# A change to a kernel

A Trainium2 kernel in raw Bass. Each change is traced through the code before it is run; then its result is given, and at the end why.

## The inputs

From the reference program:

~~~python
kernel_name = 'mk_flamingo_gated_d1_seqx_r4_3c7e83'
~~~

The reference program's inputs, by name, type and shape:

~~~text
x: float32 [16, 512, 256]
ctx_1024: float32 [16, 1601, 256]
g_xattn: float32 [1]
g_ffn: float32 [1]
L0_xattn_Wq: float32 [256, 256]
L0_xattn_bq: float32 [256]
L0_xattn_Wk: float32 [256, 256]
L0_xattn_bk: float32 [256]
L0_xattn_Wv: float32 [256, 256]
L0_xattn_bv: float32 [256]
L0_xattn_Wo: float32 [256, 256]
L0_xattn_bo: float32 [256]
L0_ffn_gw1: float32 [64, 256]
L0_ffn_gb1: float32 [64]
L0_ffn_gw2: float32 [8, 64]
L0_ffn_gb2: float32 [8]
L0_ffn_qWm: float32 [256, 256]
L0_ffn_qU: float32 [8, 256, 16]
L0_ffn_qS: float32 [8, 16]
L0_ffn_qV: float32 [8, 16, 256]
L0_ffn_qb: float32 [256]
L0_ffn_kWm: float32 [256, 256]
L0_ffn_kU: float32 [8, 256, 16]
L0_ffn_kS: float32 [8, 16]
L0_ffn_kV: float32 [8, 16, 256]
L0_ffn_kb: float32 [256]
L0_ffn_vWm: float32 [256, 256]
L0_ffn_vU: float32 [8, 256, 16]
L0_ffn_vS: float32 [8, 16]
L0_ffn_vV: float32 [8, 16, 256]
L0_ffn_vb: float32 [256]
L0_ffn_oWm: float32 [256, 256]
L0_ffn_oU: float32 [8, 256, 16]
L0_ffn_oS: float32 [8, 16]
L0_ffn_oV: float32 [8, 16, 256]
L0_ffn_ob: float32 [256]
~~~

## The kernel

This version passes the check below. Parts that the changes do not touch are left out, as marked.

~~~python
from contextlib import ExitStack
import concourse.bass as bass
from concourse import mybir
F32 = mybir.dt.float32
BF16 = mybir.dt.bfloat16
ALU = mybir.AluOpType
ACT = mybir.ActivationFunctionType
AX = mybir.AxisListType
B, T, C = 16, 512, 256
KEYS = 1601
H, D = 16, 16
G, J = 4, 4
QT = T // 128
CC = C // 128
EX, RANK, GH = 8, 16, 64
VW = D + 1
VPAD = J * VW + 32 - VW
EPS = 1e-5
QSCALE = float(D) ** -0.5
TERMS = [(0, 0), (0, 1), (1, 0), (1, 1), (0, 2), (2, 0)]
# ... lines 21 to 62 stand in the diff
        self.cross = cross
        self.keys = KEYS if cross else T
        self.nk = -(-self.keys // 128)
        self.kr = [min(128, self.keys - 128 * k) for k in range(self.nk)]
        self.nc = -(-self.keys // 512)
        self.cw = [min(512, self.keys - 512 * c) for c in range(self.nc)]
        self.k_tiles = [("K", c, m) for c in range(self.nc) for m in ((0, 1) if self.cw[c] > 256 else (2,))]
# ... lines 70 to 107 stand in the diff
                here[g * n + i].append(op)
            here[g * n + final].append(("MS", (g + 1) % G))
            here[g * n + m_at].append(("M", (g + 1) % G))
        self.early = []
        for g in range(G):
            window = [i % (G * n) for i in range(g * n + final, (g + 1) * n + final)]
            mx = self.maxima((g + 2) % G)
            ops = [op for i in window for op in here[i]] + mx
# ... lines 116 to 118 left out
            for i in window:
# ... lines 120 to 122 left out
                while mx and vector * until <= work * tensor:
                    here[i].append(mx.pop(0))
                    tensor += self.tensor_cost(here[i][-1])
                    vector += self.vector_cost(here[i][-1])
                    if g == G - 1 and i >= G * n - (n - final):
                        self.early.append(here[i][-1])
                tensor += 2 * T
# ... lines 130 to 143 stand in the diff
                    out.append(("PV", (s - 1) % (G * self.nk)))
# ... lines 145 to 165 stand in the diff
    tiles, jobs = st.tiles, st.jobs
    NT = J * NK
    STEPS = G * NK
    LAST_V = ("V", len(st.v_jobs) - 1)
    LAST_K = {c: [k for k in st.k_tiles if k[1] == c][-1] for c in range(NC)}
    ctx = ExitStack()
    with ctx:
        def sb(name, shape, dt=F32):
            return ctx.enter_context(nc.sbuf_tensor(f"{tag}_{name}", shape, dt))
        def sem(name):
            return sems.enter_context(nc.semaphore(f"{tag}_{name}"))
        ring = [ctx.enter_context(nc.psum_tensor(f"{tag}_ring{i}", [128, 2, 512], F32)) for i in range(2)]
        tile = [ctx.enter_context(nc.psum_tensor(f"{tag}_tile{i}", [128, 512], F32)) for i in range(3)]
        heads = ctx.enter_context(nc.psum_tensor(f"{tag}_heads", [128, 512], F32))
        xt = sb("xt", [128, QT, C])
        xT = sb("xT", [128, CC, T])
# ... lines 182 to 185 left out
        rest = sb("rest", [128, CC, 512])
        parts = [sb(f"parts{i}", [128, 3, CC, 512], BF16) for i in range(2)]
        kst = sb("kst", [128, G, J, st.keys], BF16)
        qst = sb("qst", [128, G, J, T], BF16)
# ... lines 190 to 196 left out
        stats = sb("stats", [128, QT, 6])
# ... lines 198 to 202 left out
        mxp = sb("mxp", [128, 2 * QT, 2, NC])
# ... lines 204 to 227 left out
            coef = sb("coef", [128, 4])
# ... lines 229 to 238 left out
            lg = sb("lg", [1, EX])
# ... lines 240 to 242 left out
            pick = sb("pick", [1, 2, EX])
            gates = sb("gates", [1, 2, EX])
# ... lines 245 to 247 left out
        pool_past, sp_past, dve_past, pe_past = (sem(f"{e}_past") for e in ("pool", "sp", "dve", "pe"))
# ... lines 249 to 252 left out
        x_loaded = sem("x_loaded")
# ... lines 254 to 256 left out
        parts_out = [sem(f"parts_out{i}") for i in range(2)]
# ... lines 258 to 261 left out
        tile_done = sem("tile_done")
# ... lines 263 to 269 left out
        split = sem("split")
# ... lines 271 to 281 left out
        x_rows = x_in.rearrange("b (p t) c -> b p t c", t=QT)
# ... lines 283 to 290 left out
        def flags(b):
            known = isinstance(b, int)
            return not (known and b == 0), not (known and b == B - 1), not (known and b >= B - 2)
# ... lines 294 to 299 left out
        def _(sp):
# ... lines 301 to 311 left out
            sp.dma_start(xt[:], x_rows[0]).then_inc(x_loaded, 16)
            if cross:
                sp.dma_start(cT[:], ctxT[0].rearrange("(c p) k -> p c k", p=128)).then_inc(ctx_loaded, 16)
            for dst, src in loads:
                sp.dma_start(dst, src).then_inc(w_loaded, 16)
            qd, kd = stacks
            def write_parts(b, c):
# ... lines 319 to 333 stand in the diff
                    sp.wait_ge(parts_out[buffer], b * per_batch + here)
                    sp.sem_inc(sp_past, 1)
            def stacks_read(b):
                for g in range(G):
                    sp.wait_ge(fill_done[g], b * (FILL_DMAS * 16))
                    sp.sem_inc(sp_past, 1)
            def fill(b, g):
                if not (isinstance(b, int) and b == 0):
                    sp.wait_ge(tile_full, last_score(b, g) + 1)
                for stack, src in ((qst, qd), (kst, kd)):
                    sp.dma_start(stack[0:96, g, 0:2, :], src[2 * g].rearrange("s d h n -> (s d) h n"))\
                        .then_inc(fill_done[g], 16)
                    sp.dma_start(stack[64:128, g, 2:4, :], src[2 * g + 1, 0:4].rearrange("s d h n -> (s d) h n"))\
                        .then_inc(fill_done[g], 16)
# ... lines 348 to 358 stand in the diff
            parts_in_dram(0)
            for g in range(3):
# ... lines 361 to 366 stand in the diff
                        sp.sem_inc(sp_past, 1)
                    sp.dma_start(xres[:], x_rows[b - 1]).then_inc(xres_loaded, 16)
                if prep and cross:
                    sp.wait_ge(ring_free, jobs.before(b, LAST_V) + 1)
# ... lines 371 to 380 stand in the diff
                        write_parts(b + 1, -1)
                if post:
                    sp.wait_ge(ring_free, jobs.at(b, ("O", 1)) + 1)
                    sp.sem_inc(sp_past, 1)
                    sp.dma_start(out_rows[b - 1], xo[:]).then_inc(stored, 16)
                if prep:
# ... lines 387 to 391 left out
            over_batches(sp, body)
            sp.wait_ge(ring_free, jobs.at(B - 1, ("O", 1)) + 1)
            sp.dma_start(xres[:], x_rows[B - 1]).then_inc(xres_loaded, 16)
            sp.wait_ge(ring_free, jobs.at("tail", ("O", 1)) + 1)
            sp.dma_start(out_rows[B - 1], xo[:]).then_inc(stored, 16)
            sp.wait_ge(stored, 16 * B)
# ... lines 398 to 404 stand in the diff
            def job(where, b, op):
                slot, kind = ring[jobs.slot(where, op)], op[0]
                slot_free(where, jobs, op, ring_free, ("W", 2) if kind == "V" and not cross else None)
# ... lines 408 to 417 stand in the diff
                        mm = pe.transpose(slot[:, 0, 128 * qt:128 * qt + 128], hsb[:, 128 * qt:128 * qt + 128], ident[:])
                elif kind == "O":
                    pe.wait_ge(tile_done, tiles.at(where, ("aT", 1)) + 1)
                    if not cross:
                        pe.wait_ge(wo_kept, b + 1)
                    for i in range(2):
                        qt = 2 * op[1] + i
                        for c in range(CC):
                            mm = pe.matmul(slot[:, 0, 256 * i:256 * i + 256], attnT[:, c, 128 * qt:128 * qt + 128],
                                           wT["o"][:, c, :], start=(c == 0), stop=(c == CC - 1))
                elif kind == "V":
# ... lines 429 to 431 left out
                    for i, kt in enumerate(range(k0, k1)):
                        for c in range(CC):
                            mm = pe.matmul(slot[0:KR[kt], i // 2, 256 * (i % 2):256 * (i % 2) + 256],
                                           cT[:, c, 128 * kt:128 * kt + KR[kt]], wT["v"][:, c, :],
                                           start=(c == 0), stop=(c == CC - 1))
                elif kind == "lg":
                    pe.wait_ge(tile_done, tiles.at(where, ("h",)) + 1)
                    pe.sem_inc(pe_past, 1)
                    mm = pe.matmul(slot[0:1, 0, 0:EX], hid[:], gw2[:], start=True, stop=True)
                elif kind == "W":
                    pe.wait_ge(uc_ready, b + 1)
                    for c in range(CC):
                        mm = pe.matmul(slot[:, 0, 256 * c:256 * c + 256], vw[:, op[1], 128 * c:128 * c + 128],
                                       uc[:, op[1], :], start=True, stop=True)
                mm.then_inc(ring_full, 1)
# ... lines 447 to 453 stand in the diff
                        pe.wait_ge(tile_done, tiles.at("prologue", ("M", 0)) + 1)
                    rows = KROWS[j // 2]
                    mm = pe.matmul(bank[0:KR[kt], :], kst[0:rows, g, j, 128 * kt:128 * kt + KR[kt]],
                                   qst[0:rows, g, j, :], start=True, stop=True)
                elif kind == "M":
                    pe.wait_ge(m_step, b * (5 * G) + 5 * (op[1] + 1))
                    for i in range(2 * QT):
                        mm = pe.transpose(bank[:, 64 * i:64 * i + 64].bitcast(BF16), mparts[:, i, :], identb[:])
                elif kind in ("xT", "aT"):
                    if kind == "xT":
                        pe.wait_ge(xhat_ready, b + 1)
                    else:
                        pe.wait_ge(ring_free, jobs.at(where, ("OT", G - 1)) + 1)
                    src, c = (xt if kind == "xT" else attn), op[1]
# ... lines 468 to 473 stand in the diff
                    for c in range(CC):
                        mm = pe.matmul(bank[:, :], wT["q"][:, c, 128 * m:128 * m + 128], xT[:, c, :],
                                       start=(c == 0), stop=(c == CC - 1))
                elif kind == "K":
                    _, k, which = op
                    if cross:
                        pe.wait_ge(ctx_loaded, b * 16 + 16)
                    else:
                        pe.wait_ge(ring_free, jobs.at(where, ("W", 1)) + 1)
                    for m in ((0, 1) if which == 2 else (which,)):
                        out = bank[:, CW[k] * m:CW[k] * (m + 1)] if which == 2 else bank[:, 0:CW[k]]
                        for c in range(CC):
                            mm = pe.matmul(out, wT["k"][:, c, 128 * m:128 * m + 128],
                                           cT[:, c, 512 * k:512 * k + CW[k]], start=(c == 0), stop=(c == CC - 1))
                elif kind == "h":
                    for c in range(CC):
                        mm = pe.matmul(bank[0:GH, 0:1], gw1[:, c, :], pooled[:, c:c + 1],
                                       start=(c == 0), stop=(c == CC - 1))
                elif kind == "gb":
                    pe.wait_ge(gate_step, b * GATE_STEPS + 15)
                    mm = pe.matmul(bank[:, 0:EX], ones[:], gates[:, 1, :], start=True, stop=True)
                mm.then_inc(tile_full, 1)
            def pv_step(b, s, exps):
                g, kt = divmod(s, NK)
                pe.wait_ge(tile_done, exps + 1)
                if kt == 0:
                    pe.wait_ge(v_packed, b * G + g + 1)
                    if not (isinstance(b, int) and b == 0 and g == 0):
                        pe.wait_ge(heads_copied, b * G + g)
                for j in range(J):
                    mm = pe.matmul(heads[32 * j:32 * j + 32, :], vp[g % 2][0:KR[kt], kt, VW * j:VW * j + 32],
                                   prob[s % NPROB][0:KR[kt], j, :], start=(kt == 0), stop=(kt == NK - 1))
                mm.then_inc(pv_done, 1)
            pe.wait_ge(w_loaded, 16 * n_weights)
# ... lines 508 to 519 stand in the diff
                        one(b, st.batch_of(b, op), op)
                    elif op[1] < STEPS - 1:
                        pv_step(b, op[1], tiles.at(b, ("S", *divmod(op[1], NK), J - 1)))
# ... lines 523 to 530 stand in the diff
            act.wait_ge(w_loaded, 16 * n_weights)
            act.activation(gate[:], gate[:], ACT.Tanh).then_inc(gate_tanh, 1)
            act.wait_ge(const_dve, CONST_DVE)
            act.wait_ge(const_pool, CONST_POOL)
            def tile_use(where, b, op):
                bank, kind = tile[tiles.slot(where, op)], op[0]
                if kind == "S":
                    _, g, kt, j = op
                    s = g * NK + kt
                    if j == 0 and not (isinstance(b, int) and b == 0 and s < NPROB):
                        act.wait_ge(pv_done, b * STEPS + s - NPROB + 1)
                    act.wait_ge(tile_full, tiles.at(where, op) + 1)
                    done = act.activation(prob[s % NPROB][0:KR[kt], j, :], bank[0:KR[kt], :], ACT.Exp)
                    done.then_inc(tile_done, 1)
                    return
                if kind == "Q" or kind == "K":
                    c = op[1]
                    if kind == "K" and c >= 2:
                        act.wait_ge(split, b * st.splits + 4 + 4 * (c - 2) + 2)
                    elif not (isinstance(b, int) and b == 0):
                        act.wait_ge(split, b * st.splits)
                act.wait_ge(tile_full, tiles.at(where, op) + 1)
                if kind == "M":
# ... lines 554 to 556 left out
                    done = act.activation(qst[96:99, g, 0:2, :], seen[96:99], ACT.Copy)
                elif kind == "aT":
                    done = act.activation(attnT[:, op[1], :], bank[:, :], ACT.Copy)
                elif kind == "xT" and cross:
                    done = act.activation(xT[:, op[1], :], bank[:, :], ACT.Copy)
                elif kind == "xT":
                    done = act.activation(xT[:, op[1], :], bank[:, :], ACT.Copy, accum_out=pooled[:, op[1]:op[1] + 1])
                elif kind == "Q":
                    m = op[1]
                    done = act.activation(qf[:, m, :], bank[:, :], ACT.Identity, bias=bq[:, m:m + 1], scale=QSCALE)
                elif kind == "K":
                    _, c, which = op
                    for m in ((0, 1) if which == 2 else (which,)):
                        src = bank[:, CW[c] * m:CW[c] * (m + 1)] if which == 2 else bank[:, 0:CW[c]]
                        done = act.activation(kf[c % 2][:, m, 0:CW[c]], src, ACT.Identity, bias=bk[:, m:m + 1])
                elif kind == "h":
                    done = act.activation(hid[:], bank[0:GH, 0:1], ACT.Relu, bias=gb1[:], scale=1.0 / T)
                elif kind == "gb":
                    done = act.activation(gsb[:], bank[:, 0:EX], ACT.Copy)
                done.then_inc(tile_done, 1)
            def copy_heads(b, g, last_ot):
                act.wait_ge(pv_done, b * STEPS + (g + 1) * NK)
# ... lines 579 to 591 stand in the diff
                    elif op[0] == "HC":
                        g = op[1]
# ... lines 594 to 600 stand in the diff
            dve.memset(vs[:], 0.0).then_inc(const_dve, 1)
            dve.memset(vp[0][:], 1.0).then_inc(const_dve, 1)
            dve.memset(vp[1][:], 1.0).then_inc(const_dve, 1)
            dve.memset(mparts[:], 0.0).then_inc(const_dve, 1)
            dve.wait_ge(const_pool, CONST_POOL)
# ... lines 606 to 616 left out
            def layernorm_stats(b):
                dve.wait_ge(x_loaded, b * 16 + 16)
                if not isinstance(b, int) or b > 0:
                    dve.wait_ge(xhat_ready, b)
                for qt in range(QT):
                    last = dve.bn_stats(stats[:, qt, :], xt[:, qt, :])
                last.then_inc(stats_step, 1)
                dve.wait_ge(stats_step, b + 1)
                dve.sem_inc(dve_past, 1)
                for qt in range(QT):
                    last = dve.bn_aggr(mv[:, qt, :], stats[:, qt, :])
                last.then_inc(stats_done, 1)
            def job(where, b, op):
                slot, kind = ring[jobs.slot(where, op)], op[0]
# ... lines 631 to 633 left out
                if kind == "V" and op[1] == 0 and not (isinstance(b, int) and b == 0):
                    dve.wait_ge(v_packed, b * G)
                if kind == "O":
                    dve.wait_ge(xb_ready, b + 1)
                    if not (isinstance(b, int) and b == 0):
                        dve.wait_ge(stored, b * 16)
                if kind == "W" and op[1] == 3 and not (isinstance(b, int) and b == 0):
                    dve.wait_ge(wo_kept, b)
# ... lines 642 to 648 stand in the diff
                    dve.reciprocal(rden[:], seen[:, :, :, D]).then_inc(den_ready, 1)
                    dve.wait_ge(den_ready, b * G + g + 1)
                    done = dve.tensor_tensor(
                        attn[:, :, D * J * g:D * J * (g + 1)].rearrange("p q (j d) -> p q j d", j=J),
                        seen[:, :, :, 0:D], rden[:].unsqueeze(3).broadcast_to([128, QT, J, D]), ALU.mult)
                elif kind == "O":
                    i = 2 * op[1]
                    done = dve.tensor_tensor(xo[:, i:i + 2, :].rearrange("p q c -> p (q c)"),
                                             xres[:, i:i + 2, :].rearrange("p q c -> p (q c)"), slot[:, 0, :], ALU.add)
                elif kind == "V":
                    k0, k1 = st.v_jobs[op[1]]
                    kr = KR[k1 - 1]
                    done = dve.tensor_tensor(
# ... lines 662 to 664 left out
                elif kind == "lg":
                    done = dve.tensor_tensor(lg[:], gb2[:], slot[0:1, 0, 0:EX], ALU.add)
                elif kind == "W":
                    i = op[1]
                    done = dve.tensor_tensor(wall[:, i].rearrange("p c n -> p (c n)"),
                                             wm[:, i].rearrange("p c n -> p (c n)"), slot[:, 0, :], ALU.add)
                done.then_inc(ring_free, 1)
                if kind == "lg":
                    choose(b, n)
            def max_parts(b, g, maxima):
                k = b * (5 * G) + 5 * g
                at = lambda part: mparts[:, :, 32 + part:128:64]
                dve.wait_ge(ring_free, maxima + 1)
                dve.tensor_reduce(negm[:], mxp[:], AX.X, ALU.max, negate=True).then_inc(m_step, 1)
                dve.wait_ge(m_step, k + 1)
                dve.tensor_copy(at(0), negm[:]).then_inc(m_step, 1)
                dve.wait_ge(m_step, k + 2)
                dve.tensor_tensor(mrest[:], negm[:], at(0), ALU.subtract).then_inc(m_step, 1)
                dve.wait_ge(m_step, k + 3)
                dve.tensor_copy(at(1), mrest[:]).then_inc(m_step, 1)
                dve.wait_ge(m_step, k + 4)
                dve.tensor_tensor(at(2), mrest[:], at(1), ALU.subtract).then_inc(m_step, 1)
                dve.wait_ge(m_step, k + 5)
            def coefficients(b, gates_copied):
                k = b * GATE_STEPS + 15
                dve.wait_ge(tile_done, gates_copied + 1)
                dve.tensor_tensor(gsel[:], onehot[:], gsb[:], ALU.mult).then_inc(gate_step, 1)
                dve.wait_ge(gate_step, k + 1)
                dve.tensor_reduce(csum[:], gsel[:], AX.X, ALU.add).then_inc(gate_step, 1)
                dve.wait_ge(gate_step, k + 2)
                dve.tensor_scalar(coef[:], sv[:], csum[:], None, ALU.mult).then_inc(gate_step, 1)
            def choose(b, n):
                k = [b * GATE_STEPS]
                def done(op):
# ... lines 699 to 711 left out
                dve.wait_ge(gate_exp, b + 1)
                done(dve.tensor_scalar(top[:, 6:7], top[:, 5:6], 1.0, None, ALU.add))
                done(dve.reciprocal(top[:, 7:8], top[:, 6:7]))
                done(dve.tensor_scalar(gates[:, 0, :], pick[:, 1, :], top[:, 5:6], None, ALU.mult))
                done(dve.tensor_tensor(gates[:, 0, :], gates[:, 0, :], pick[:, 0, :], ALU.add))
# ... lines 717 to 741 stand in the diff
            pool.memset(ident[:], 0.0).then_inc(const_pool, 1)
            pool.wait_ge(const_pool, 1)
            pool.affine_select(out=ident[:], in_=ident[:], compare_op=ALU.not_equal, fill=1.0, base=0,
                               pattern=[[-1, 128]], channel_multiplier=1).then_inc(const_pool, 1)
            pool.wait_ge(const_pool, 2)
            pool.memset(kst[96:128, :, 0:2, :], 1.0).then_inc(const_pool, 1)
            pool.wait_ge(const_pool, 3)
            pool.memset(kst[32:64, :, 2:4, :], 0.0).then_inc(const_pool, 1)
            pool.wait_ge(const_pool, 4)
            pool.memset(qst[32:64, :, 2:4, :], 0.0).then_inc(const_pool, 1)
            pool.wait_ge(const_pool, 5)
            pool.memset(kst[32:35, :, 2:4, :], 1.0).then_inc(const_pool, 1)
# ... lines 754 to 773 left out
            def layernorm(b):
                k = b * 3
                pool.wait_ge(stats_done, b + 1)
                pool.sem_inc(pool_past, 1)
                pool.tensor_scalar(veps[:], mv[:, :, 1], EPS, None, ALU.add).then_inc(ln_step, 1)
                pool.tensor_scalar(nmean[:], mv[:, :, 0], -1.0, None, ALU.mult).then_inc(ln_step, 1)
                pool.wait_ge(ln_step, k + 2)
                pool.sem_inc(pool_past, 1)
                pool.tensor_tensor(rstd[:], veps[:], nhalf[:], ALU.pow).then_inc(ln_step, 1)
                pool.wait_ge(ln_step, k + 3)
                pool.sem_inc(pool_past, 1)
                for qt in range(QT):
                    last = pool.tensor_scalar(xt[:, qt, :], xt[:, qt, :], nmean[:, qt:qt + 1], rstd[:, qt:qt + 1],
                                              ALU.add, ALU.mult)
                last.then_inc(xhat_ready, 1)
            def split_parts(b, c, number):
                src, made = (qf[:], ("Q", 1)) if c < 0 else (kf[c % 2][:, :, 0:CW[c]], LAST_K[c])
                buffer, here, per_batch = parts_written(c)
                out = parts[buffer][:, :, :, 0:src.shape[2]]
                n = b * st.splits + 4 * (c + 1)
                if c >= 1 or not (isinstance(b, int) and b == 0):
                    pool.wait_ge(parts_out[buffer], b * per_batch + here - len(TERMS) * 16)
                    pool.sem_inc(pool_past, 1)
                pool.wait_ge(tile_done, number(made) + 1)
                pool.sem_inc(pool_past, 1)
                r = rest[:, :, 0:src.shape[2]]
                pool.tensor_copy(out[:, 0], src).then_inc(split, 1)
                pool.wait_ge(split, n + 1)
                pool.sem_inc(pool_past, 1)
                pool.tensor_tensor(r, src, out[:, 0], ALU.subtract).then_inc(split, 1)
                pool.wait_ge(split, n + 2)
                pool.sem_inc(pool_past, 1)
                pool.tensor_copy(out[:, 1], r).then_inc(split, 1)
                pool.wait_ge(split, n + 3)
                pool.sem_inc(pool_past, 1)
                pool.tensor_tensor(out[:, 2], r, out[:, 1], ALU.subtract).then_inc(split, 1)
                pool.wait_ge(split, n + 4)
                pool.sem_inc(pool_past, 1)
            def pack_v(b, g, number):
                if number is not None:
                    pool.wait_ge(ring_free, number(LAST_V) + 1)
                    pool.sem_inc(pool_past, 1)
                if not (isinstance(b, int) and b == 0 and g < 2):
                    pool.wait_ge(pv_done, b * STEPS + (g - 1) * NK)
                    pool.sem_inc(pool_past, 1)
                for j in range(J):
                    last = pool.tensor_copy(vp[g % 2][:, :, VW * j:VW * j + D],
                                            vs[:, :, D * (J * g + j):D * (J * g + j + 1)])
                last.then_inc(v_packed, 1)
            def residual(b):
                pool.wait_ge(xres_loaded, b * 16 + 16)
                pool.sem_inc(pool_past, 1)
                for qt in range(QT):
                    last = pool.tensor_tensor(xres[:, qt, :], xres[:, qt, :], bo[:], ALU.add)
                last.then_inc(xb_ready, 1)
            def gate_exponential(b):
                pool.wait_ge(gate_step, b * GATE_STEPS + 10)
                pool.sem_inc(pool_past, 1)
                pool.tensor_tensor(top[:, 5:6], euler[:], top[:, 4:5], ALU.pow).then_inc(gate_exp, 1)
            def scale_u(b):
                pool.wait_ge(gate_step, b * GATE_STEPS + 18)
                pool.sem_inc(pool_past, 1)
                for i in range(4):
                    last = pool.tensor_scalar(uc[:, i, :], uT[:, i, :], coef[:, i:i + 1], None, ALU.mult)
                last.then_inc(uc_ready, 1)
            def keep_wo(b, number):
                pool.wait_ge(ring_free, number + 1)
                pool.sem_inc(pool_past, 1)
                pool.tensor_copy(wT["o"][:], wall[:, 3]).then_inc(wo_kept, 1)
# ... lines 843 to 855 stand in the diff
                job_here = lambda op: jobs.at(b, op)
                if post:
                    residual(b - 1)
                pack_v(b, 1, None)
# ... lines 860 to 888 stand in the diff
    def parts(name, n):
        return nc.dram_tensor(name, (2 * G, len(TERMS), D, 2, n), BF16, kind="Internal").ap()
    with ExitStack() as sems:
        run_stage(nc, Stage(True), sems, x, y, ctxT, wx, (parts("cross_q", T), parts("cross_k", KEYS)), "cross")
        run_stage(nc, Stage(False), sems, y, out, None, we, (parts("expert_q", T), parts("expert_k", T)), "expert")
# ... lines 894 to 933 left out
~~~

## The check

Each version is built for the chip and then run in the instruction-level simulator with its race detector on. The run must end, and the outputs must be finite and agree with the reference within bounds. A version can fail by a data race, a semaphore race, a deadlock, NaN or inf, wrong values, a read of memory that it has not written, or a refusal by the build. The simulator fills memory that was never written with NaN and refuses most reads of bytes that still belong to an earlier tile.

## Change 1, to the kernel above

~~~diff
--- before.py
+++ after.py
@@ -21,42 +21,39 @@
 MROW = [96, 32]
 KROWS = [99, 128]
 FILL_DMAS = 6
-TAIL_JOBS = [("OT", G - 1), ("O", 0), ("O", 1)]
-TAIL_TILES = [("aT", 0), ("aT", 1)]
 NPROB = 4
 class Ring:
-    def __init__(self, depth, prologue, plans, members, tail):
+    def __init__(self, depth, plans, members):
         pick = lambda ops: {op: n for n, op in enumerate(op for op in ops if op[0] in members)}
         self.depth = depth
         self.loc = {kind: pick(ops) for kind, ops in plans.items()}
-        self.loc["prologue"] = pick(prologue)
-        self.loc["tail"] = {op: n for n, op in enumerate(tail)}
-        self.n_pro = len(self.loc["prologue"])
         self.per_iter = len(self.loc["mid"])
         assert self.per_iter % depth == 0
     def base(self, b):
+        size = {kind: len(uses) for kind, uses in self.loc.items()}
+        start = size["opening"] + size["prologue"]
+        if isinstance(b, str):
+            return {"opening": 0, "prologue": size["opening"]}[b] if b != "tail" else self.base(B - 1) + size["last"]
         if isinstance(b, int) and b == 0:
-            return self.n_pro
-        return b * self.per_iter + (self.n_pro + len(self.loc["first"]) - self.per_iter)
-    def end(self):
-        return self.base(B - 1) + len(self.loc["last"])
-    def context(self, b):
-        if isinstance(b, str):
-            return (0 if b == "prologue" else self.end()), self.loc[b]
-        return self.base(b), self.loc[kind_of(b)]
+            return start
+        if isinstance(b, int) and b == B - 1:
+            return self.base(B - 2) + size["nearly"]
+        return b * self.per_iter + (start + size["first"] - self.per_iter)
+    def uses(self, b):
+        return self.loc[kind_of(b)]
     def at(self, b, op):
-        base, loc = self.context(b)
-        return base + loc[op]
+        return self.base(b) + self.uses(b)[op]
     def slot(self, b, op):
-        base, loc = self.context(1 if not isinstance(b, (int, str)) else b)
-        return (base + loc[op]) % self.depth
+        return self.at(b if isinstance(b, (int, str)) else 1, op) % self.depth
     def before(self, b, op):
-        if isinstance(b, int) and b == 0:
-            return self.loc["prologue"][op]
+        if isinstance(b, int):
+            return self.at(b - 1 if b else "prologue", op)
         return self.base(b) + (self.loc["mid"][op] - self.per_iter)
 def kind_of(b):
+    if isinstance(b, str):
+        return b
     if isinstance(b, int):
-        return {0: "first", B - 1: "last"}.get(b, "mid")
+        return {0: "first", B - 2: "nearly", B - 1: "last"}.get(b, "mid")
     return "mid"
 class Stage:
     def __init__(self, cross):
@@ -70,38 +67,47 @@
         self.v_jobs = [(0, 2), (2, 4), (4, 6), (6, 8), (8, 10), (10, 11), (11, 12), (12, 13)] if cross else [(0, 4)]
         self.splits = 4 + 4 * self.nc
         q, v = [("Q", 0), ("Q", 1)], [("V", i) for i in range(len(self.v_jobs))]
-        xt = [("xT", 0), ("xT", 1)]
-        gates = [] if cross else [("h",), ("lg",), ("gb",), ("coef",)] + [("W", i) for i in range(4)]
+        gates = [] if cross else [("h",), ("lg",), ("gb",), ("coef",)]
+        w = [] if cross else [("W", i) for i in range(4)]
+        opening = [("xT", 0), ("xT", 1)] + gates
         here = self.place()
-        self.prologue = xt + gates + q + self.k_tiles + v + self.maxima(0) + [("MS", 0), ("M", 0)] + self.early
-        plans = {"first": self.iteration(here, False, True), "mid": self.iteration(here, True, True),
-                 "last": self.iteration(here, True, False)}
-        self.plans = plans
-        self.tiles = Ring(3, self.prologue, plans, ("S", "M", "xT", "aT", "Q", "K", "h", "gb"), TAIL_TILES)
-        self.jobs = Ring(2, self.prologue, plans, ("max", "OT", "O", "V", "lg", "W"), TAIL_JOBS)
+        self.plans = {
+            "opening": opening,
+            "prologue": [("stats",)] + w + q + self.k_tiles + v + opening + self.maxima(0)
+                        + [("MS", 0), ("M", 0)] + self.early,
+            "first": self.iteration(here, False, True, True),
+            "mid": self.iteration(here, True, True, True),
+            "nearly": self.iteration(here, True, True, False),
+            "last": self.iteration(here, True, False, False),
+            "tail": [("OT", G - 1), ("aT", 0), ("aT", 1), ("O", 0), ("O", 1)],
+        }
+        self.tiles = Ring(3, self.plans, ("S", "M", "xT", "aT", "Q", "K", "h", "gb"))
+        self.jobs = Ring(2, self.plans, ("max", "OT", "O", "V", "lg", "W"))
     def maxima(self, g):
-        return [("max", g, hp, qt, c) for hp in range(2) for qt in range(QT) for c in range(self.nc)]
+        whole = [c for c in range(self.nc) if self.cw[c] == 512]
+        rest = [c for c in range(self.nc) if self.cw[c] < 512]
+        return [op for hp in range(2) for op in [("max", g, hp, qt, c) for qt in range(QT) for c in whole]
+                + [("max", g, hp, None, c) for c in rest]]
     def place(self):
         k, n = self.k_tiles, self.nk * J
         if self.cross:
             at = [
-                [(2, ("xT", 0)), (3, ("xT", 1)), (8, ("Q", 0)), (9, ("OT", 3)), (13, ("aT", 0)), (14, ("aT", 1)),
-                 (15, ("Q", 1)), (22, ("O", 0)), (27, k[0]), (33, k[1]), (39, ("O", 1)), (45, k[2])],
-                [(0, k[3]), (9, ("OT", 0)), (14, k[4]), (24, k[5]), (34, k[6]), (49, ("stats",))],
+                [(2, ("Q", 0)), (6, ("Q", 1)), (9, ("OT", 3)), (13, ("aT", 0)), (14, ("aT", 1)),
+                 (18, ("O", 0)), (24, k[0]), (30, k[1]), (36, ("O", 1)), (43, k[2])],
+                [(0, k[3]), (9, ("OT", 0)), (14, k[4]), (24, k[5]), (34, k[6]), (46, ("stats",))],
                 [(8, ("V", 0)), (9, ("OT", 1)), (18, ("V", 1)), (27, ("V", 2)), (36, ("V", 3)), (46, ("V", 4))],
-                [(4, ("V", 5)), (9, ("OT", 2)), (15, ("V", 6)), (25, ("V", 7))],
+                [(4, ("V", 5)), (9, ("OT", 2)), (15, ("V", 6)), (25, ("V", 7)), (30, ("xT", 0)), (31, ("xT", 1))],
             ]
             final, m_at = 38, 44
         else:
             at = [
-                [(0, ("xT", 0)), (1, ("xT", 1)), (3, ("h",)), (4, ("lg",)), (5, ("OT", 3)), (7, ("aT", 0)), (8, ("aT", 1)),
-                 (9, ("O", 0)), (10, ("gb",)), (11, ("O", 1)), (12, ("coef",)), (15, ("W", 0))],
-                [(0, ("W", 1)), (1, ("Q", 0)), (2, ("Q", 1)), (4, k[0]), (5, ("OT", 0)), (6, k[1]), (10, ("W", 2)),
-                 (13, ("W", 3))],
-                [(5, ("OT", 1)), (8, ("V", 0)), (11, ("stats",))],
-                [(5, ("OT", 2))],
+                [(0, ("W", 0)), (1, ("W", 1)), (2, ("Q", 0)), (3, ("Q", 1)), (4, k[0]), (5, ("OT", 3)), (6, k[1]),
+                 (7, ("aT", 0)), (8, ("aT", 1)), (11, ("O", 0)), (14, ("O", 1))],
+                [(1, ("W", 2)), (5, ("OT", 0)), (8, ("stats",)), (13, ("W", 3))],
+                [(5, ("OT", 1)), (7, ("V", 0)), (9, ("xT", 0)), (10, ("xT", 1)), (12, ("h",)), (13, ("lg",))],
+                [(5, ("OT", 2)), (8, ("gb",)), (10, ("coef",))],
             ]
-            final, m_at = 8, 12
+            final, m_at = 9, 12
         here = [[] for _ in range(G * n)]
         for g in range(G):
             for i, op in at[g]:
@@ -130,14 +136,12 @@
             before = here[(window[-1] + 1) % (G * n)]
             before[0:0] = mx
         return here
-    def iteration(self, here, post, prep):
+    def iteration(self, here, post, prep, ahead):
+        there = {-1: post, 0: True, 1: prep, 2: ahead}
         out = []
         for i, ops in enumerate(here):
             s, j = divmod(i, J)
-            for op in ops:
-                whose = self.batch_of(0, op)
-                if (whose == 0 or (whose < 0 and post) or (whose > 0 and prep)):
-                    out.append(op)
+            out += [op for op in ops if there[self.batch_of(0, op)]]
             out.append(("S", s // self.nk, s % self.nk, j))
             if j == J - 1:
                 if s or post:
@@ -145,21 +149,23 @@
                 if s % self.nk == 0 and (s or post):
                     out.append(("HC", (s // self.nk - 1) % G))
         return out
-    def batch_of(self, b, job):
-        if job[0] in ("aT", "O") or job == ("OT", G - 1):
+    def batch_of(self, b, op):
+        if op[0] in ("aT", "O") or op == ("OT", G - 1):
             return b - 1
-        if job[0] in ("OT", "S") or (job[0] in ("max", "M", "MS") and job[1] > 0 and job not in self.early):
+        if op[0] in ("OT", "S") or (op[0] in ("max", "M", "MS") and op[1] > 0 and op not in self.early):
             return b
+        if op[0] in ("xT", "h", "lg", "gb", "coef", "stats"):
+            return b + 2
         return b + 1
     def tensor_cost(self, op):
         if op[0] == "max":
-            return 2 * self.cw[op[4]]
+            return 2 * self.cw[op[4]] * (1 if op[3] is not None else QT)
         if op[0] == "K":
             return 2 * 4 * self.cw[op[1]] * (2 if op[2] == 2 else 1)
         return {"V": 4096, "Q": 4096, "O": 4096, "W": 2048}.get(op[0], 512)
     def vector_cost(self, op):
         if op[0] == "max":
-            return 2 * self.cw[op[4]] + 220
+            return self.tensor_cost(op) + 220
         return {"V": 730, "OT": 1000, "O": 730, "W": 730, "lg": 3000}.get(op[0], 0)
 def run_stage(nc, st, sems, x_in, x_out, ctxT, w, stacks, tag):
     cross, NK, NC, KR, CW = st.cross, st.nk, st.nc, st.kr, st.cw
@@ -319,15 +325,15 @@
                 buffer = (c + 1) % 2
                 width = T if c < 0 else CW[c]
                 cols = slice(0, T) if c < 0 else slice(512 * c, 512 * c + CW[c])
-                sp.wait_ge(split, b * st.splits + 4 * (c + 2))
-                sp.sem_inc(sp_past, 1)
-                for s, term in enumerate(TERMS):
-                    if c < 0:
-                        sp.dma_start(qd[:, s, :, :, cols], parts[buffer][:, term[0], :, 0:width])\
-                            .then_inc(parts_out[buffer], 16)
-                    else:
-                        sp.dma_start(kd[:, s, :, :, cols], parts[buffer][:, term[1], :, 0:width])\
-                            .then_inc(parts_out[buffer], 16)
+                which = 0 if c < 0 else 1
+                dst = qd if c < 0 else kd
+                for part, step in ((0, 1), (1, 3), (2, 4)):
+                    sp.wait_ge(split, b * st.splits + 4 * (c + 1) + step)
+                    sp.sem_inc(sp_past, 1)
+                    for s, term in enumerate(TERMS):
+                        if term[which] == part:
+                            sp.dma_start(dst[:, s, :, :, cols], parts[buffer][:, part, :, 0:width])\
+                                .then_inc(parts_out[buffer], 16)
             def parts_in_dram(b):
                 for c in (NC - 2, NC - 1):
                     buffer, here, per_batch = parts_written(c)
@@ -348,11 +354,11 @@
                     sp.dma_start(stack[0:32, g, 2:4, :], src[2 * g + 1, 4:6].rearrange("s d h n -> (s d) h n"))\
                         .then_inc(fill_done[g], 16)
             def last_score(b, g):
-                if isinstance(b, int) and b == 1:
-                    return tiles.at(0, ("S", g, NK - 1, J - 1))
+                if isinstance(b, int):
+                    return tiles.at(b - 1, ("S", g, NK - 1, J - 1))
                 return tiles.base(b) + (tiles.loc["mid"][("S", g, NK - 1, J - 1)] - tiles.per_iter)
             sp.wait_ge(const_pool, CONST_POOL)
-            sp.wait_ge(tile_done, tiles.at("prologue", ("xT", 1)) + 1)
+            sp.wait_ge(tile_done, tiles.at("opening", ("xT", 1)) + 1)
             sp.dma_start(xt[:], x_rows[1]).then_inc(x_loaded, 16)
             for c in range(-1, NC):
                 write_parts(0, c)
@@ -361,6 +367,10 @@
                 fill(0, g)
             def body(b):
                 post, prep, ahead = flags(b)
+                if ahead:
+                    sp.wait_ge(tile_done, tiles.before(b, ("xT", 1)) + 1)
+                    sp.sem_inc(sp_past, 1)
+                    sp.dma_start(xt[:], x_rows[b + 2]).then_inc(x_loaded, 16)
                 if post:
                     if not isinstance(b, int) or b > 1:
                         sp.wait_ge(ring_free, jobs.before(b, ("O", 1)) + 1)
@@ -371,10 +381,6 @@
                     sp.sem_inc(sp_past, 1)
                     sp.dma_start(cT[:], ctxT[b + 1].rearrange("(c p) k -> p c k", p=128)).then_inc(ctx_loaded, 16)
                 fill(b, 3)
-                if ahead:
-                    sp.wait_ge(tile_done, tiles.at(b, ("xT", 1)) + 1)
-                    sp.sem_inc(sp_past, 1)
-                    sp.dma_start(xt[:], x_rows[b + 2]).then_inc(x_loaded, 16)
                 if prep:
                     stacks_read(b + 1)
                     if cross:
@@ -398,7 +404,7 @@
         @block.tensor
         def _(pe):
             def slot_free(where, ring, op, done, after=None):
-                base, loc = ring.context(where)
+                base, loc = ring.base(where), ring.uses(where)
                 least = max(loc[op] - ring.depth + 1, loc[after] + 1 if after else -10 ** 9)
                 if not isinstance(base, int) or base + least > 0:
                     pe.wait_ge(done, base + least)
@@ -408,10 +414,12 @@
                 if kind == "max":
                     _, g, hp, qt, c = op
                     pe.wait_ge(fill_done[g], b * (FILL_DMAS * 16) + FILL_DMAS * 16)
-                    for e in range(2):
-                        j, r = 2 * e + hp, 64 * e
-                        mm = pe.matmul(slot[:, 1 - e, 0:CW[c]], qst[r:r + 64, g, j, 128 * qt:128 * qt + 128],
-                                       kst[r:r + 64, g, j, 512 * c:512 * c + CW[c]], start=True, stop=True)
+                    for i, qt in enumerate([qt] if qt is not None else range(QT)):
+                        for e in range(2):
+                            j, r = 2 * e + hp, 64 * e
+                            mm = pe.matmul(slot[:, 1 - e, i * CW[c]:(i + 1) * CW[c]],
+                                           qst[r:r + 64, g, j, 128 * qt:128 * qt + 128],
+                                           kst[r:r + 64, g, j, 512 * c:512 * c + CW[c]], start=True, stop=True)
                 elif kind == "OT":
                     pe.wait_ge(heads_copied, b * G + op[1] + 1)
                     for qt in range(QT):
@@ -447,7 +455,7 @@
             def tile_use(where, b, op):
                 n, kind = tiles.slot(where, op), op[0]
                 bank = tile[n]
-                slot_free(where, tiles, op, tile_done, {"Q": ("xT", 1), "h": ("xT", 1)}.get(kind))
+                slot_free(where, tiles, op, tile_done, {"h": ("xT", 1)}.get(kind))
                 if kind == "S":
                     _, g, kt, j = op
                     if isinstance(b, int) and (b, g, kt) == (0, 0, 0):
@@ -468,6 +476,8 @@
                     for qt in range(QT):
                         mm = pe.transpose(bank[:, 128 * qt:128 * qt + 128], src[:, qt, 128 * c:128 * c + 128], ident[:])
                 elif kind == "Q":
+                    if cross and kind_of(where) == "prologue":
+                        pe.wait_ge(tile_done, tiles.at("opening", ("xT", 1)) + 1)
                     if not cross:
                         pe.wait_ge(ring_free, jobs.at(where, ("W", 0)) + 1)
                     m = op[1]
@@ -508,12 +518,13 @@
             pe.wait_ge(const_dve, CONST_DVE)
             pe.wait_ge(const_pool, CONST_POOL)
             def one(where, b, op):
-                if op in jobs.context(where)[1]:
+                if op in jobs.uses(where):
                     job(where, b, op)
-                elif op in tiles.context(where)[1]:
+                elif op in tiles.uses(where):
                     tile_use(where, b, op)
-            for op in st.prologue:
-                one("prologue", 0, op)
+            for b, where in ((-2, "opening"), (-1, "prologue")):
+                for op in st.plans[where]:
+                    one(where, st.batch_of(b, op), op)
             def body(b):
                 for op in st.plans[kind_of(b)]:
                     if op[0] != "PV":
@@ -523,8 +534,8 @@
                     else:
                         pv_step(b - 1, STEPS - 1, tiles.base(b) - 1)
             over_batches(pe, body)
-            pv_step(B - 1, STEPS - 1, tiles.end() - 1)
-            for op in (TAIL_JOBS[0], *TAIL_TILES, *TAIL_JOBS[1:]):
+            pv_step(B - 1, STEPS - 1, tiles.base("tail") - 1)
+            for op in st.plans["tail"]:
                 one("tail", B - 1, op)
         @block.scalar
         def _(act):
@@ -579,13 +590,13 @@
                 if last_ot is not None:
                     act.wait_ge(ring_full, last_ot + 1)
                 act.activation(hsb[:], heads[:], ACT.Copy).then_inc(heads_copied, 1)
-            for op in st.prologue:
-                if op in tiles.loc["prologue"]:
-                    tile_use("prologue", 0, op)
+            for b, where in ((-2, "opening"), (-1, "prologue")):
+                for op in tiles.uses(where):
+                    tile_use(where, st.batch_of(b, op), op)
             def body(b):
                 post, _, _ = flags(b)
                 for op in st.plans[kind_of(b)]:
-                    if op in tiles.loc[kind_of(b)]:
+                    if op in tiles.uses(b):
                         tile_use(b, st.batch_of(b, op), op)
                     elif op == ("HC", G - 1):
                         copy_heads(b - 1, G - 1, jobs.before(b, ("OT", G - 2)))
@@ -594,7 +605,7 @@
                         copy_heads(b, g, jobs.at(b, ("OT", (g - 1) % G)) if g or post else None)
             over_batches(act, body)
             copy_heads(B - 1, G - 1, jobs.at(B - 1, ("OT", G - 2)))
-            for op in TAIL_TILES:
+            for op in tiles.uses("tail"):
                 tile_use("tail", B - 1, op)
         @block.vector
         def _(dve):
@@ -642,7 +653,12 @@
                 dve.wait_ge(ring_full, n + 1)
                 if kind == "max":
                     _, g, hp, qt, c = op
-                    done = dve.tensor_reduce(mxp[:, QT * hp + qt, :, c], slot[:, :, 0:CW[c]], AX.X, ALU.max)
+                    if qt is not None:
+                        out, seen = mxp[:, QT * hp + qt, :, c], slot[:, :, 0:CW[c]]
+                    else:
+                        out = mxp[:, QT * hp:QT * (hp + 1), :, c].rearrange("p q e -> p e q")
+                        seen = slot[:, :, 0:QT * CW[c]].rearrange("p e (q k) -> p e q k", q=QT)
+                    done = dve.tensor_reduce(out, seen, AX.X, ALU.max)
                 elif kind == "OT":
                     g = op[1]
                     seen = slot[:, 0, :].rearrange("p (q j d) -> p q j d", q=QT, j=J)
@@ -717,25 +733,22 @@
                 done(dve.tensor_scalar(gates[:, 1, :], gates[:, 0, :], top[:, 7:8], None, ALU.mult))
             layernorm_stats(0)
             def one(where, b, op):
-                if op in jobs.context(where)[1]:
+                if op in jobs.uses(where):
                     job(where, b, op)
                 elif op[0] == "MS":
-                    max_parts(b, op[1], jobs.at(where, ("max", op[1], 1, QT - 1, NC - 1)))
+                    max_parts(b, op[1], jobs.at(where, st.maxima(op[1])[-1]))
                 elif op[0] == "coef":
                     coefficients(b, tiles.at(where, ("gb",)))
-            for op in st.prologue:
-                one("prologue", 0, op)
-                if op == ("xT", 1):
-                    layernorm_stats(1)
+                elif op[0] == "stats":
+                    layernorm_stats(b)
+            for b, where in ((-2, "opening"), (-1, "prologue")):
+                for op in st.plans[where]:
+                    one(where, st.batch_of(b, op), op)
             def body(b):
-                _, _, ahead = flags(b)
                 for op in st.plans[kind_of(b)]:
-                    if op[0] != "stats":
-                        one(b, st.batch_of(b, op), op)
-                    elif ahead:
-                        layernorm_stats(b + 2)
+                    one(b, st.batch_of(b, op), op)
             over_batches(dve, body)
-            for op in TAIL_JOBS:
+            for op in st.plans["tail"]:
                 one("tail", B - 1, op)
         @block.gpsimd
         def _(pool):
@@ -843,13 +856,17 @@
             tile_pro = lambda op: tiles.at("prologue", op)
             job_pro = lambda op: jobs.at("prologue", op)
             layernorm(0)
-            layernorm(1)
             if not cross:
                 gate_exponential(0)
                 scale_u(0)
+            layernorm(1)
             for c in range(-1, NC):
                 split_parts(0, c, tile_pro)
+            if not cross:
+                gate_exponential(1)
             pack_v(0, 0, job_pro)
+            if not cross:
+                scale_u(1)
             def body(b):
                 post, prep, ahead = flags(b)
                 tile_here = lambda op: tiles.at(b, op)
@@ -860,29 +877,32 @@
                 if cross:
                     if prep:
                         split_parts(b + 1, -1, tile_here)
+                        split_parts(b + 1, 0, tile_here)
                     pack_v(b, 2, None)
                     if prep:
-                        split_parts(b + 1, 0, tile_here)
                         split_parts(b + 1, 1, tile_here)
-                    pack_v(b, 3, None)
-                    if prep:
                         split_parts(b + 1, 2, tile_here)
                         split_parts(b + 1, 3, tile_here)
+                    pack_v(b, 3, None)
+                    if ahead:
+                        layernorm(b + 2)
+                    if prep:
+                        pack_v(b + 1, 0, job_here)
                 else:
-                    if prep:
-                        gate_exponential(b + 1)
-                    keep_wo(b, jobs.at(b, ("O", 1)) if post else job_pro(("W", 3)))
-                    if prep:
-                        scale_u(b + 1)
-                    pack_v(b, 2, None)
                     if prep:
                         split_parts(b + 1, -1, tile_here)
                         split_parts(b + 1, 0, tile_here)
+                    keep_wo(b, jobs.at(b, ("O", 1)) if post else job_pro(("W", 3)))
+                    pack_v(b, 2, None)
+                    if ahead:
+                        layernorm(b + 2)
                     pack_v(b, 3, None)
-                if ahead:
-                    layernorm(b + 2)
-                if prep:
-                    pack_v(b + 1, 0, job_here)
+                    if ahead:
+                        gate_exponential(b + 2)
+                    if prep:
+                        pack_v(b + 1, 0, job_here)
+                    if ahead:
+                        scale_u(b + 2)
             over_batches(pool, body)
             residual(B - 1)
 def flamingo_layer(nc, x, ctxT, wx, we, y, out):
~~~

### Trace

1. Hunks in order:
- Ring/Stage: the plans become opening, prologue, first, mid, nearly, last, tail. `base`, `at`, `slot`, `before` are rewritten. `batch_of` puts xT, h, lg, gb, coef and stats at b+2. The short key chunk (c=3, 65 wide) becomes one max job for four query tiles.
- SP: `write_parts` issues per part. The `xt` load moves to the top of the body.
- PE: max matmuls write at `i * CW[c]`; Q loses its xT wait except in the cross prologue.
- ACT and DVE: loops over the plans; a new reduce shape.
- Pool: splits, layernorm, gates and packs are reordered.

2. Ring arithmetic. Cross tiles per mid: 208 S + 4 M + 2 xT + 2 aT + 2 Q + 7 K = 225 = 3·75. Cross jobs: 4·2·(12+1)=104, plus 4 OT, 2 O, 8 V = 118, even. Expert tiles: 64+4+2+2+2+2+h+gb = 78 = 3·26; jobs 32+4+2+1+1+4 = 44. Both asserts hold. `base(1)` = start+first; `base(15)` = base(14)+nearly; the tail starts at base(15)+last. PE, DVE and ACT walk the same plans, so the numbers agree.

3. Does `before` hold when the preceding plan is "first"? The formula gives base(1)+loc_mid−per_iter. Ops missing from "first" (OT3, aT, O) all sit in group 0 before xT, LAST_V and the last score of group 0, so the end-aligned count is right. Integer b uses `at(b - 1, op)`, which covers b=15 after the shorter "nearly". `over_batches` is left out; `flags` tests b >= B-2 only when b is known, which fits a peeled b=14.

4. Batch numbers. Opening with b=-2: xT and gates are batch 0. Prologue with b=-1: stats, xT, gates are batch 1; W, Q, K, V, max(0), MS(0) and early are batch 0. Body 0: stats is 2. `layernorm_stats(0)` remains in front. The DVE sequence is 0,1,2,…, matching `stats_step >= b+1`.

5. `xt` reuse. Body b loads rows b+2 after `tiles.before(b, ("xT", 1))`, the xT of batch b+1; for b=0 that is the prologue one. ACT's tile_done follows the PE transposes that read `xt`, which follow `xhat_ready`. One load is in flight at a time. The wait is met in iteration b-1, group 3, before anything SP does in body b, so no cycle.

6. Does Q read `xT` too early now? Cross prologue: the explicit wait on opening xT1. Cross body 0: after xT1 come M0, S0, S1, then Q0 (early has only max jobs, not tiles). Q0 is xT1+4, and its slot wait of n−2 covers xT1. Later iterations have about twenty more S tiles between. Expert prologue: xT1, h, gb, Q0; n−2 = xT1+1 covers xT1 exactly. h keeps `("xT", 1)`, in the same plan each time.

7. Can ACT overwrite `xT` for b+2 while Q, K or V for b+1 read it? Expert V is at group 2 position 7, xT at 9; in the prologue V also precedes xT. The Trainium skill's TensorE page says matmuls start and complete in program order, so tile_full of the transposes implies those reads ended.

8. `write_parts`. Pool raises split to n+1 with part 0 written, n+3 with part 1, n+4 with part 2. SP waits for 1, 3, 4. Each term matches exactly one part: six DMAs, 96 per chunk, as before. Pool only reads part 0 or part 1 while they go out; the next overwrite waits for parts_out.

9. Grouped max. Outputs: i·65 to 260 columns, within the 512-column bank. Row tile e=0 always writes bank 1, e=1 bank 0, so two row tiles never share a bank. Each start=True clears bits, not data, so the earlier 65 columns stay. DVE input is [128,2,4,65], output `p e q` is [128,2,4]: three free dims, reduction over X. All 8·2·4 mxp entries are written. Legal and complete.

10. MS waits on `st.maxima(op[1])[-1]`. Could the last max of group 1 be early, making this name a later job? Lines of `place` are left out, but the loop spreads by `vector * until <= work * tensor`; early positions are 14 of 52 (cross) and 7 of 16 (expert), while the last max needs most of the vector work behind it. Leftovers go in front of MS. This appears safe.

11. Cross Pool order: split −1, 0, pack 2, splits 1,2,3, pack 3, layernorm, pack 0. ACT's K c=2 (group 1, 14) needs split 0, which needs K at 24 and 30 of group 0. K c=3 (34) needs split 1, behind pack 2, which needs PV 12, issued at group 1 position 3. Split 2 needs the DRAM write of chunk 0; SP's visible O1 wait is at 36 of group 0, though its later lines are left out. V0 at group 2 position 8 needs pack 3, behind split 3 (K at 34, group 1) and PV 25 (group 2 position 3). xT at 30 in group 3 needs layernorm, which needs stats at group 1 position 46. No cycle.

12. Expert Pool: splits need K at 4 and 6, and those need W1 at 1, whose uc came from the previous `scale_u`. keep_wo needs O1 at 14. Layernorm needs stats at group 1 position 8; xT is at group 2 position 9. Pack 3 needs PV 7, issued at group 2 position 3, before V at 7 and lg at 13. DVE in `choose` waits for gate_exp, whose Pool predecessors are all satisfied by then. coef at group 3 position 10 precedes `scale_u`. Prologue: gate_exponential(0) and scale_u(0) come before layernorm(1), and DVE does coef(0) before stats(1); consistent. Later gate_exponential(1) follows splits(0), whose Q and K precede lg(1).

13. Reused gate buffers. scale_u(b+2) overwrites `uc` after coef(b+2) on DVE, which comes after DVE waited for ring_full of W3(b+1); the PE reads are over. `coef` is rewritten after W(b+1), which needed uc_ready. `gates` is rewritten after coef waited for the gb tile. `wall[:, 3]` is rewritten only after `dve.wait_ge(wo_kept, b)`. V still waits for W2, K for W1, Q for W0, each in the same plan.

14. Tail: OT, aT0, aT1, O0, O1 on PE in the old order; DVE ignores aT; ACT takes both aT. `tiles.base("tail") - 1` is the last S. `last_score` for b=15 is at(14), in "nearly".

15. Weighing: no fault found. The riskiest access is Q's read of `xT` without its own wait, closed by the slot wait n−2 and the explicit opening wait in the cross prologue. Residual risk lies in left-out `place` and SP lines. The forecast is a pass.

Verdict before the run: it passes the check (chance of passing: 85 in 100).

### Result

The version passed the check.

## Why change 1 passed

A near version deadlocked:

~~~text
DeadlockException: Deadlock detected!
simulate(): machine quiescent with 8 timeline(s) still parked — deadlock:
  Core 0: PL waits for PE, PE waits for DVE, DVE waits for PL.
  The program has branches, so an instruction said to be still to come may never run.
  Core 0: PL is stuck at I-16354 (EventSemaphore, just before kernel.py:833): expert_pv_done (Sem155) is 7 and must be >= 8. PE I-12281 (Matmult, kernel.py:514) would add 1, but comes 12 instructions after I-12264, where PE is stuck; 56 more instructions would add to it.
[cut]
~~~

From that version to this one:

~~~diff
--- before.py
+++ after.py
@@ -105,5 +105,5 @@
                  (7, ("aT", 0)), (8, ("aT", 1)), (11, ("O", 0)), (14, ("O", 1))],
                 [(1, ("W", 2)), (5, ("OT", 0)), (8, ("stats",)), (13, ("W", 3))],
-                [(1, ("V", 0)), (5, ("OT", 1)), (9, ("xT", 0)), (10, ("xT", 1)), (12, ("h",)), (13, ("lg",))],
+                [(5, ("OT", 1)), (7, ("V", 0)), (9, ("xT", 0)), (10, ("xT", 1)), (12, ("h",)), (13, ("lg",))],
                 [(5, ("OT", 2)), (8, ("gb",)), (10, ("coef",))],
             ]
~~~

The likeliest breakage is the expert stage's move of V. In body b the V job belongs to batch b+1, so DVE waits `v_packed` at (b+1)·4, after all four packs of batch b. The last, `pack_v(b, 3, ...)`, waits for `pv_done` at b·16 + 2·4, which for b=0 is 8. The eighth increment comes from PV 7, issued with the last score of step 8, at group 2 position 3. `(7, ("V", 0))` puts V behind it. The layernorm that Pool does before pack 3 needs stats at group 1 position 8, also earlier.

The near version had `(1, ("V", 0))`, ahead of PV 7. Its message fits: Pool stuck with `expert_pv_done` 7, needing 8; the PE matmul that would add 1 comes 12 instructions after PE's stuck one; PE waits for DVE, DVE for Pool. The printed part names neither the PE nor the DVE wait. Likely DVE sat at `dve.wait_ge(v_packed, b * G)`, and PE at a wait on a ring slot that DVE had not freed.

The deciding rule comes from the code: each queue meets its waits in program order, so on PE the PV must come before the first job that waits for V's ring slot; V at position 7 puts it before V itself. The message confirms the cycle.

The trace in hindsight. The forecast was right. Step 12 decided it: pack 3 needs PV 7 at group 2 position 3, before V at 7. Step 5 is false for the expert stage: it says the wait "is met in iteration b-1, group 3", but expert xT 1 sits at group 2 position 10; only the cross one is in group 3. The conclusion survives, since both lie before body b. Steps 10 and 11 leaned partly on left-out lines of `place` and of SP, and step 3 on the unseen `over_batches`; the passing run settles these doubts for the simulator. On a chip: not run.

To carry over. When a job moves in a static schedule shared by several engines, follow its consumer's waits through the other engine's queue to the producing instruction, and check that this instruction is issued before the moved job.
